# A change to a kernel

A Trainium2 kernel in raw Bass. Each change is traced through the code before it is run; then its result is given, and at the end why.

## The inputs

The reference program's inputs, by name, type and shape:

~~~text
x: float32 [3125, 256]
src: int32 [100000]
dst: int32 [100000]
node_type_24: int32 [3125]
L0_gnn_emb: float32 [24, 256]
L0_gnn_le_W1: float32 [1024, 512]
L0_gnn_le_b1: float32 [1024]
L0_gnn_ln_g: float32 [1024]
L0_gnn_ln_b: float32 [1024]
L0_gnn_le_W2: float32 [256, 1024]
L0_gnn_le_b2: float32 [256]
L0_gnn_W1: float32 [256, 256]
L0_gnn_al1: float32 [4, 64]
L0_gnn_ar1: float32 [4, 64]
L0_gnn_b1: float32 [256]
L0_gnn_W2: float32 [256, 256]
L0_gnn_al2: float32 [4, 64]
L0_gnn_ar2: float32 [4, 64]
L0_gnn_b2: float32 [256]
L0_ffn_gate_w: float32 [256, 8]
L0_ffn_gate_b: float32 [8]
L0_ffn_w1: float32 [8, 256, 1024]
L0_ffn_b1: float32 [8, 1024]
L0_ffn_w2: float32 [8, 1024, 256]
L0_ffn_b2: float32 [8, 256]
L1_gnn_W_w: float32 [256, 256]
L1_gnn_W_b: float32 [256]
L1_gnn_U_w: float32 [256, 256]
L1_gnn_U_b: float32 [256]
L1_gnn_V_w: float32 [256, 256]
L1_gnn_V_b: float32 [256]
L1_gnn_attn_l: float32 [256]
L1_gnn_attn_r: float32 [256]
L1_gnn_gamma: float32 [256]
L1_gnn_beta: float32 [256]
L1_ffn_W1: float32 [256, 1024]
L1_ffn_b1: float32 [1024]
L1_ffn_Wg: float32 [1024, 8]
L1_ffn_bg: float32 [8]
L1_ffn_Wd: float32 [8, 1024, 256]
L1_ffn_bd: float32 [8, 256]
~~~

## The kernel

This version passes the check below. Parts that the changes do not touch are left out, as marked.

~~~python
from contextlib import ExitStack
import numpy as np
import concourse.bass as bass
from concourse import mybir
F32 = mybir.dt.float32
BF16 = mybir.dt.bfloat16
I32 = mybir.dt.int32
U32 = mybir.dt.uint32
ALU = mybir.AluOpType
ACT = mybir.ActivationFunctionType
AX = mybir.AxisListType
ds = bass.ds
P = 128
N = 3125
D = 256
# ... lines 16 to 19 left out
EC = -(-E // P)
ET = 4
EG = ET * P
NG = (E + NB * (EG - 1)) // EG
UN = 4
NG = -(-NG // UN) * UN
GC = -(-NG // P)
H = 4
HD = D // H
HW = HD + 1
# ... lines 30 to 49 left out
CP = CG // 2
CW = 20
NL = 4
CK = NB * CW
SPAN = [(0, 8), (2, 12), (6, 16), (8, 20)]
FULL = ET - 1
# ... lines 56 to 59 left out
DC = 512
MT = P // H
# ... lines 62 to 67 left out
QC = QR + QM
QB = -(-N // 32)
NG4 = NB * QC
RR = 4
RING = 12
QP = 32
ST = 3 * QP
# ... lines 75 to 109 left out
    def sb(name, shape, dt=F32):
        return ctx.enter_context(nc.sbuf_tensor(stage + name, shape, dt))
    def ps(name, shape, dt=F32):
        return ctx.enter_context(nc.psum_tensor(stage + name, shape, dt))
# ... lines 114 to 120 left out
    def sem(name):
        sems.append(nc.alloc_semaphore(stage + name))
        return sems[-1]
# ... lines 124 to 143 left out
        self.nc, self.C, self.A, self.p = nc, C, A, p
# ... lines 145 to 229 left out
def stage_sort(nc, C, A):
    with ExitStack() as ctx:
        sb, ps, sem = alloc(nc, ctx, "sort_")
# ... lines 233 to 239 left out
        pair = [sb(f"pair{k}", [P, 2], I32) for k in range(2)]
# ... lines 241 to 325 left out
def stage_encode_count(nc, C, A):
    with ExitStack() as ctx:
        sb, ps, sem = alloc(nc, ctx, "encode_")
# ... lines 329 to 334 left out
        with ExitStack() as early:
# ... lines 336 to 343 left out
            hi = sb("hi", [CP, 2, EG], I32); d0 = sb("d0", [CP, 2]); rel = sb("rel", [CP, 2, EG]); low = sb("low", [CP, 2, EG]); key = sb("key", [CP, 2, EG])
# ... lines 345 to 365 left out
            with nc.Block(no_gpsimd_drain=True) as block:
                @block.sync
                def _(sp):
# ... lines 369 to 384 left out
                    for t, name in ((dsts, "dst"), (srcs, "src")):
                        rows = A[name][0:full * EC].rearrange("(p c) -> p c", c=EC)
# ... lines 387 to 578 left out
        sb, ps, sem = alloc(nc, ctx, "mix_")
        one = sb("one", [P, 1])
        xn = [sb(f"xn{k}", [P, D]) for k in range(2)]
        oh = [sb(f"ohl{k}", [P, ST]) for k in range(2)]
        xT = [sb(f"xT{k}", [P, KC * P]) for k in range(2)]
        ohT = [sb(f"ohlT{k}", [ST, P], BF16) for k in range(2)]
# ... lines 585 to 594 left out
        s_oh = sem("s_oh"); s_cnt = sem("s_cnt"); s_add = sem("s_add"); s_away = sem("s_away"); s_L = sem("s_L"); s_back = sem("s_back"); s_Lp = sem("s_Lp")
# ... lines 596 to 598 left out
        def own(g, j):
            lo, hi = SPAN[j]
# ... lines 601 to 606 left out
        def to_count(g, j):
            lo, hi = (0, CW) if j == FULL else SPAN[j]
# ... lines 609 to 636 left out
                def add(g):
                    at = v.value_load(d0i[0:1, g:g + 1], min_val=0, max_val=N - 1)
                    a = C.cnt[:, :, ds(at, CW)]
                    v.wait_ge(s_cnt, g + 1)
                    if g > 0:
                        v.wait_ge(s_add, g)
                    nc.vector.tensor_tensor(a, a, counted(g), ALU.add).then_inc(s_add, 1)
# ... lines 644 to 829 left out
def stage_scores(nc, C, layer):
    with ExitStack() as ctx:
        sb, ps, sem = alloc(nc, ctx, f"scores{layer}_")
# ... lines 833 to 840 left out
        with nc.Block(no_gpsimd_drain=True) as block:
            @block.sync
            def _(sp):
# ... lines 844 to 848 left out
                for c in range(2):
                    rows = C.rise_d[c * DC // P * H:(c + 1) * DC // P * H, :]
# ... lines 851 to 900 left out
def stage_attend_dense(nc, C, layer):
    with ExitStack() as ctx:
        sb, ps, sem = alloc(nc, ctx, f"dense{layer}_")
# ... lines 904 to 914 left out
        with nc.Block(no_gpsimd_drain=True) as block:
            @block.sync
            def _(sp):
                with when_near(C, sp, 1):
                    for c in range(2, NDC):
                        sp.wait_ge(s_used, c - 1)
                        rows = C.rise_d[c * (DC // P) * H:(c * (DC // P) + blocks(c)) * H, :]
# ... lines 922 to 948 left out
            def _(act):
                with when_near(C, act, 1):
# ... lines 951 to 957 left out
                    def keep(c):
                        for b in range(blocks(c)):
                            u = c * (DC // P) + b
                            rows = min(P, width(c) - b * P)
# ... lines 962 to 965 left out
                            for a in range(NQ):
                                lo, hi = a * MT, min(HW, (a + 1) * MT)
# ... lines 968 to 972 left out
            def _(pe):
                with when_near(C, pe, 1):
                    def turn(c, b):
                        u = c * (DC // P) + b
                        rows = min(P, width(c) - b * P)
# ... lines 978 to 984 left out
                    for c in range(NDC):
                        n = width(c)
                        for q in range(NB):
# ... lines 988 to 990 left out
                            for a in range(NQ):
                                lo = min(a * MT, HW - MT)
# ... lines 993 to 1002 left out
def stage_attend(nc, C, A, table, layer):
    with ExitStack() as ctx:
        sb, ps, sem = alloc(nc, ctx, f"attend{layer}_")
# ... lines 1006 to 1008 left out
        oh = [sb(f"oh{k}", [P, ET, P]) for k in range(2)]
        ohT = [sb(f"ohT{k}", [P, EG]) for k in range(2)]
# ... lines 1011 to 1023 left out
        s_use = sem("s_use"); s_init = sem("s_init"); s_sel = sem("s_sel"); s_go = sem("s_go")
# ... lines 1025 to 1031 left out
        with nc.Block(no_gpsimd_drain=True) as block:
# ... lines 1033 to 1171 left out
            def _(pe):
                with when_near(C, pe, 0):
# ... lines 1174 to 1191 left out
                    def expand(g, k, blk):
                        pe.wait_ge(s_em, g + 1)
                        for j in range(ET):
                            t = nc.tensor.matmul(p_ex[:, j, :], ohT[k % 2][:, j * P:j * P + P], C.em[:, ds(blk * 2 * H, 2 * H)], start=True, stop=True)
                        t.then_inc(s_ex, 1)
# ... lines 1197 to 1220 left out
def stage_between(nc, C, A):
    with ExitStack() as ctx:
        sb, ps, sem = alloc(nc, ctx, "between_")
# ... lines 1224 to 1230 left out
        s_t = sem("s_t"); s_tc = sem("s_tc"); s_f = sem("s_f"); s_row = sem("s_row")
# ... lines 1232 to 1300 left out
def stage_route(nc, C, A):
    with ExitStack() as ctx:
        sb, ps, sem = alloc(nc, ctx, "route_")
# ... lines 1304 to 1322 left out
        with nc.Block(no_gpsimd_drain=True) as block:
            @block.sync
            def _(sp):
# ... lines 1326 to 1330 left out
                rows = A["dst"][0:full * EC].rearrange("(p c) -> p c", c=EC)
# ... lines 1332 to 1357 left out
            def _(v):
# ... lines 1359 to 1471 left out
                v.wait_ge(s_nil, 2)
# ... lines 1473 to 1484 left out
            def _(act):
                for b in range(NB + 1):
# ... lines 1487 to 1489 left out
                    if b >= 1:
                        act.wait_ge(s_t, b)
                        if b >= 3:
                            act.wait_ge(s_l, b - 2)
                        nc.scalar.copy(xT[(b - 1) % 2][:, :], p_t[(b - 1) % 2][:, 0:KC * P]).then_inc(s_tc, 1)
# ... lines 1495 to 1497 left out
            def _(pe):
                pe.wait_ge(s_w, 48)
                def turn(b):
# ... lines 1501 to 1505 left out
                    t.then_inc(s_t, 1)
# ... lines 1507 to 1520 left out
                pe.wait_ge(s_nil, 2)
# ... lines 1522 to 1530 left out
def stage_experts(nc, C, A):
    with ExitStack() as ctx:
        sb, ps, sem = alloc(nc, ctx, "experts_")
# ... lines 1534 to 1541 left out
        s_t = sem("s_t"); s_tc = sem("s_tc"); s_h = sem("s_h"); s_hc = sem("s_hc")
# ... lines 1543 to 1553 left out
        s_base = sem("s_base"); s_q = sem("s_q"); s_cnt = sem("s_cnt"); s_b = sem("s_b"); s_tot = sem("s_tot")
# ... lines 1555 to 1559 left out
        with nc.Block(no_gpsimd_drain=True) as block:
# ... lines 1561 to 1585 left out
            def _(gp):
                nc.gpsimd.iota(basei[:, :], pattern=[[P // H, QN]], base=0, channel_multiplier=0).then_inc(s_base, 1)
                nc.gpsimd.iota(sloti[:, :], pattern=[[0, 1]], base=0, channel_multiplier=1).then_inc(s_base, 1)
                def load_x(e):
                    k = e % 2
                    if e >= 2:
                        gp.wait_ge(s_t, e - 1)
# ... lines 1593 to 1608 left out
            def _(v):
                nc.vector.memset(onesq[:, :], 1.0).then_inc(s_q, 1)
                def boundaries():
                    nc.vector.tensor_scalar(qi[:, :], dst[:, :], QP.bit_length() - 1, None, ALU.arith_shift_right).then_inc(s_b, 1)
                    v.wait_ge(s_b, 1)
                    nc.vector.tensor_copy(q0[:, :], qi[:, 0:1]).then_inc(s_b, 1)
                    v.wait_ge(s_b, 2)
                    nc.vector.tensor_scalar(rel[:, :], qi[:, :], q0[:, 0:1], None, ALU.subtract).then_inc(s_b, 1)
                    nc.vector.tensor_scalar(relb[:, :], C.iota[:, 0:QN + 1], q0[:, 0:1], None, ALU.subtract).then_inc(s_b, 1)
                    v.wait_ge(s_b, 3)
# ... lines 1619 to 1623 left out
                    nc.vector.tensor_tensor(dk[:, :], nk[:, 0:QK + 1], nk[:, 1:QK + 2], ALU.subtract).then_inc(s_b, 1)
                    v.wait_ge(s_b, 5)
                    for k in range(QK + 1):
                        nc.vector.tensor_scalar(term[k][:, :], relb[:, :], float(k), dk[:, k:k + 1], ALU.is_le, ALU.mult).then_inc(s_b, 1)
                    nc.vector.tensor_copy(below[:, QN + 1:QN + 2], nk[:, QK + 1:QK + 2]).then_inc(s_b, 1)
                    v.wait_ge(s_b, QK + 6)
                    for k in range(2, QK + 1):
                        nc.vector.tensor_tensor(term[k % 2][:, :], term[k % 2][:, :], term[k][:, :], ALU.add).then_inc(s_b, 1)
                    v.wait_ge(s_b, 2 * QK + 6)
# ... lines 1633 to 1719 left out
                for e in range(NE):
# ... lines 1721 to 1729 left out
                    for t in range(TS):
                        n, w = e * TS + t, wide[t]
# ... lines 1732 to 1737 left out
            def _(act):
                for e in range(NE):
                    act.wait_ge(s_t, e + 1)
                    nc.scalar.copy(xT[:, :, :], p_t[:, :, 0:CAP]).then_inc(s_tc, 1)
# ... lines 1742 to 1745 left out
            def _(pe):
                def turn(e):
# ... lines 1748 to 1751 left out
                    for t in range(TS):
                        w = wide[t]
                        for c in range(KC):
                            m = nc.tensor.transpose(p_t[:, c, t * P:t * P + w], xi[k][0:w, t, c * P:c * P + P], C.ident[0:w, 0:w])
                    m.then_inc(s_t, 1)
                def hidden(e):
# ... lines 1758 to 1761 left out
                    for c in range(FC):
# ... lines 1763 to 1768 left out
                        if n == FC - 2:
                            pe.wait_ge(s_q, 2)
                            pe.wait_ge(s_b, QK + 6)
                            nc.tensor.matmul(p_q[:, 0:QN + 2], onesq[:, :], below[:, :], start=True, stop=True).then_inc(s_tot, 1)
                def outputs(e):
# ... lines 1774 to 1777 left out
                    for t in range(TS):
                        n, w = e * TS + t, wide[t]
# ... lines 1780 to 1790 left out
def stage_gated_in(nc, C, A):
    with ExitStack() as ctx:
        sb, ps, sem = alloc(nc, ctx, "gated_in_")
        w3 = sb("w3", [P, KC, 3 * D]); b3 = sb("b3", [1, 3 * D]); al = sb("al", [P, D]); ar = sb("ar", [P, D]); onesS = sb("onesSg", [ST, P], BF16)
        b3S = sb("b3S", [ST, 3 * D], BF16); b3m = sb("b3m", [1, 3 * D], BF16); s_bs = sem("s_bs")
# ... lines 1796 to 1805 left out
        s_one = sem("s_one"); s_xn = sem("s_xn"); s_t = sem("s_t"); s_tc = sem("s_tc"); s_a = sem("s_a"); s_row = sem("s_row"); s_x = sem("s_x")
# ... lines 1807 to 1809 left out
        with nc.Block(no_gpsimd_drain=True) as block:
            @block.sync
            def _(sp):
# ... lines 1813 to 1820 left out
                def back(b, k):
                    sp.wait_ge(s_row, b * 4 + 4)
# ... lines 1823 to 1838 left out
            def _(gp):
                def split(b, k):
                    gp.wait_ge(s_row, b * 4 + 2)
# ... lines 1842 to 1856 left out
                for b in range(NB + late):
                    if b == late - 2:
# ... lines 1859 to 1865 left out
                        nc.gpsimd.tensor_copy(b3S[QP:QP + 1, :], b3[:, :]).then_inc(s_bs, 1)
# ... lines 1867 to 1869 left out
                        nc.gpsimd.tensor_copy(b3S[2 * QP:2 * QP + 1, :], b3[:, :]).then_inc(s_bs, 1)
# ... lines 1871 to 1875 left out
            def _(v):
# ... lines 1877 to 1888 left out
                def front(b, k):
# ... lines 1890 to 1892 left out
                    from_step(2, v, s_t, b, b - 1)
# ... lines 1894 to 1898 left out
                def back(b, k):
# ... lines 1900 to 1902 left out
                    nc.vector.tensor_tensor(row[k][:, 0:D], p_a[k][:, 0, 0:D], al[:, :], ALU.mult).then_inc(s_row, 1)
                    if not isinstance(b, int) or b >= 2:
                        v.wait_ge(s_sp, b * 5 - 5)
                    nc.vector.tensor_tensor(wf[k][:, :], p_a[k][:, 0, 0:D], ar[:, :], ALU.mult).then_inc(s_row, 1)
                    v.wait_ge(s_a, b * 2 + 2)
                    nc.vector.tensor_copy(us[k][:, :], p_a[k][:, 0, D:2 * D]).then_inc(s_row, 1)
                    nc.vector.tensor_copy(row[k][:, D:2 * D], p_a[k][:, 1, 0:D]).then_inc(s_row, 1)
# ... lines 1910 to 1920 left out
            def _(act):
                nc.scalar.copy(dlb[:, :].rearrange("p (b i j) -> p b i j", i=QC, j=H), C.dlq[:, :, :].rearrange("p (b j) i -> p b i j", j=H)).then_inc(s_db, 1)
                act.wait_ge(s_dT, 1)
                nc.scalar.copy(dlT[:, 0:NR - 1, :], p_d[:, 0:NR - 1, :]).then_inc(s_dc, 1)
                rest = NB * QC * H - (NR - 1) * P
                nc.scalar.copy(dlT[0:rest, NR - 1, :], p_d[0:rest, NR - 1, :]).then_inc(s_dc, 1)
# ... lines 1927 to 1929 left out
                def back(b, k):
                    act.wait_ge(s_t, b + 1)
                    if b >= 2:
                        act.wait_ge(s_a, b * 2 - 2)
                    nc.scalar.copy(xT[k][:, :], p_t[k][:, 0:KC * P]).then_inc(s_tc, 1)
# ... lines 1935 to 1940 left out
            def _(pe):
# ... lines 1942 to 1949 left out
                def turn(b, k):
# ... lines 1951 to 1953 left out
                    for c in range(KC):
                        t = nc.tensor.transpose(p_t[k][:, c * P:c * P + P], xn[k][:, c * P:c * P + P], C.ident[:, :])
                    t.then_inc(s_t, 1)
                def products(b, k):
                    pe.wait_ge(s_tc, b + 1)
                    if b >= 2:
                        pe.wait_ge(s_row, (b - 1) * 4)
                    for a, lo, w in ((0, 0, 2 * D), (1, 2 * D, D)):
                        for kc in range(KC):
                            nc.tensor.matmul(p_a[k][:, a, 0:w], xT[k][:, kc * P:kc * P + P], w3[:, kc, lo:lo + w], start=(kc == 0), stop=False)
                        nc.tensor.matmul(p_a[k][:, a, 0:w], onesS[:, :], b3S[:, lo:lo + w], start=False, stop=True).then_inc(s_a, 1)
# ... lines 1965 to 1967 left out
                        turn(b + 1, (b + 1) % 2)
                    products(b, b % 2)
def when_even(C, eng, want):
    return eng.If(eng.value_load(C.even[0:1, 0:1], min_val=0, max_val=1) == want)
def stage_strips(nc, C, A):
    with ExitStack() as ctx:
# ... lines 1974 to 1993 stand in the diff
        s_t2 = sem("s_t2"); s_tc = sem("s_tc"); s_h = sem("s_h"); s_he = sem("s_he"); s_l = sem("s_l"); s_lg = sem("s_lg")
        BS = QR + 1
        def strips(g):
            b, i = divmod(g, QC)
            return min(H, QB - b * H) if i < QR else 1 if i == QR else 0
        def wide(g):
            return H if g % QC < QR else 1
# ... lines 2001 to 2003 left out
        def arrived(g):
            return s_g[slot(g) % RING] if g % QC <= QR else s_gs
# ... lines 2006 to 2010 left out
        def landed(g):
            return 16 * sum(strips(n) for n in range(g + 1) if arrived(n) is arrived(g)) if g % QC <= QR else 16
        def rows(g):
            return G[slot(g) % RING][:, 0:wide(g), :] if g % QC <= QR else Gs[:, :, :]
        def each_step(group, tail):
            for g in range(NG4 + 3 * QC):
                if g < NG4:
# ... lines 2018 to 2022 left out
        with nc.Block(no_gpsimd_drain=True) as block:
            @block.sync
            def _(sp):
                with when_even(C, sp, 1):
                    def load_row(g):
                        if g >= RR:
                            sp.wait_ge(s_oT, g - RR + 1)
                        sp.dma_start(row[g % RR][:, :, :].rearrange("p j e -> p (j e)"),
                                     C.dlr_d[g * H:(g + 1) * H, :].rearrange("j e -> (j e)").partition_broadcast(ST)).then_inc(s_row[g % RR], 16)
                    def load_wr(b):
                        for s in range(3):
                            sp.dma_start(wrs[b % 3][s * QP:(s + 1) * QP, :, :],
                                         C.wr_d[s, b * P:(b + 1) * P, :].rearrange("(j p) d -> p j d", p=QP)).then_inc(s_wr[b % 3], 16)
# ... lines 2036 to 2038 left out
                    for g in range(2, RR):
# ... lines 2040 to 2051 left out
                    for g in range(RR, (NB + 3) * QC + 3):
                        if g < NG4:
                            load_row(g)
                        b, i = divmod(g - 5, QC)
                        if i == 0 and b + 2 < NB:
                            if b >= 1:
                                sp.wait_ge(s_b, b * QC)
# ... lines 2059 to 2062 left out
                        for e in range(NE):
                            if last_of(e) + 8 == g:
                                sp.wait_ge(s_use, last_of(e) + 1)
# ... lines 2066 to 2078 left out
            def _(gp):
                with when_even(C, gp, 1):
                    for g in range(NG4):
                        b, i = divmod(g, QC)
                        n = slot(g)
                        if n >= RING and i <= QR:
                            gp.wait_ge(s_use, last_user(n - RING) + 1)
                        for j in range(strips(g)):
                            index = C.ixq[:, b * H + j, i, 0:1] if i < QR else C.mixed[:, b, 0:1]
                            gp.indirect_dma_start(out=G[n % RING][:, j, :], out_offset=None, in_=C.tab3[:, :],
                                                  in_offset=bass.IndirectOffsetOnAxis(ap=index, axis=0)).then_inc(arrived(g), 16)
# ... lines 2090 to 2093 left out
            def _(v):
                with when_even(C, v, 1):
                    def masks(g):
                        b, i = divmod(g, QC)
                        v.wait_ge(s_row[g % RR], 16 * (g // RR + 1))
                        if g >= 2:
                            v.wait_ge(s_b, g - 1)
                        nc.vector.tensor_scalar(ohT[g % 2][:, :], row[g % RR][:, :, :].rearrange("p j e -> p (j e)"), ip[:, 0:1], None, ALU.is_equal).then_inc(s_oT, 1)
                        if g >= 4:
                            v.wait_ge(s_sg, g - 3)
                        nc.vector.tensor_tensor(oh[g % 4][:, :, :], C.iota[:, 0:QP].unsqueeze(1).broadcast_to([P, H, QP]),
                                                C.dlq[:, b * H:(b + 1) * H, i:i + 1].broadcast_to([P, H, QP]), ALU.is_equal).then_inc(s_oh, 1)
                    nc.vector.tensor_tensor(ipt[:, :], C.ident[0:ST, :], C.iota[0:ST, :], ALU.mult).then_inc(s_ip, 1)
                    v.wait_ge(s_ip, 1)
                    nc.vector.tensor_reduce(ip[:, :], ipt[:, :], AX.X, ALU.add).then_inc(s_ip, 1)
                    v.wait_ge(s_ip, 2)
# ... lines 2110 to 2130 stand in the diff
                            v.wait_ge(s_tot, 2 * b + 2)
                            nc.vector.reciprocal(den, den).then_inc(s_d, 1)
                            v.wait_ge(s_d, 4 * b + 1)
                            nc.vector.tensor_tensor(h, h, den, ALU.mult).then_inc(s_d, 1)
                            v.wait_ge(s_u[b % 2], 16 * (b // 2 + 1))
                            v.wait_ge(s_d, 4 * b + 2)
                            nc.vector.tensor_tensor(h, h, U[b % 2][:, :], ALU.add).then_inc(s_ur, 1)
# ... lines 2138 to 2164 left out
                            v.wait_ge(s_std2, b + 1)
                            nc.vector.reciprocal(rstd2[:, :], rstd2[:, :]).then_inc(s_n, 1)
                            v.wait_ge(s_n, b + 1)
                            if b >= 2:
                                v.wait_ge(s_t2, b - 1)
                            nc.vector.tensor_scalar(xn[b % 2][:, :], x, mv2[:, 0:1], rstd2[:, 0:1], ALU.subtract, ALU.mult).then_inc(s_xn, 1)
# ... lines 2171 to 2194 stand in the diff
                            if b >= 1:
                                act.wait_ge(s_q, 6 * b)
                            nc.scalar.copy(total[:, 0:D], p_sg[b % 2][:, 0:D]).then_inc(s_tot, 1)
                            nc.scalar.activation(total[:, D:2 * D], p_sg[b % 2][:, D:2 * D], ACT.Copy, bias=1e-6).then_inc(s_tot, 1)
                        if i == 2:
                            act.wait_ge(s_var, b + 1)
# ... lines 2201 to 2204 left out
                        if i == QC + 4:
# ... lines 2206 to 2208 left out
                            nc.scalar.copy(xT[:, :], p_tl).then_inc(s_tc, 1)
# ... lines 2210 to 2218 left out
                        if i == 2 * QC + 1:
# ... lines 2220 to 2222 left out
                            nc.scalar.copy(LT[:, :], p_h[:, 0:P]).then_inc(s_lt, 1)
                        if i == 2 * QC + 3:
# ... lines 2225 to 2227 left out
                            nc.scalar.copy(hrow[:, 0:512], p_h[:, 0:512]).then_inc(s_hr, 1)
                        if i == 2 * QC + 5:
                            act.wait_ge(s_tr, 2 * b + 2)
                            nc.scalar.copy(hrow[:, 512:F], p_h[:, 512:F]).then_inc(s_hr, 1)
                    each_step(group, tail)
            @block.tensor
            def _(pe):
                with when_even(C, pe, 1):
                    def expand(g):
                        b = g // QC
# ... lines 2238 to 2249 stand in the diff
                        pe.wait_ge(s_s, g + 1)
                        pe.wait_ge(s_oh, g + 1)
                        if i == 0 and b >= 2:
                            pe.wait_ge(s_tot, 2 * b - 2)
                        for j in range(H):
                            t = nc.tensor.matmul(p_sg[b % 2][j * QP:(j + 1) * QP, :], oh[g % 4][:, j, :], sv[g % 2][:, j % wide(g), :],
                                                 start=(i == 0), stop=(i == QC - 1), tile_position=(0, j * QP))
                        t.then_inc(s_sg, 1)
# ... lines 2258 to 2269 stand in the diff
                            if b >= 1:
                                pe.wait_ge(s_hr, 2 * b - 1)
                            for c in range(KC):
                                t = nc.tensor.transpose(p_tl[:, c * P:c * P + P], xn[b % 2][:, c * P:c * P + P], C.ident[:, :])
                            t.then_inc(s_t2, 1)
                        if QC + 5 <= i < QC + 8:
# ... lines 2276 to 2285 left out
                        if i == 2 * QC:
# ... lines 2287 to 2289 left out
                            for a in range(FC // H):
                                for j in range(H):
                                    q = a * H + j
                                    t = nc.tensor.matmul(p_h[j * QP:(j + 1) * QP, 0:P], wgp[:, q, :], HT[:, q * P:q * P + P],
                                                         start=(a == 0), stop=(a == FC // H - 1), tile_position=(0, j * QP))
                            t.then_inc(s_l4, 1)
                        if i == 2 * QC + 2:
                            pe.wait_ge(s_lt, b + 1)
                            nc.tensor.matmul(p_h[:, 512:512 + NE], LT[:, :], sel[:, :], start=True, stop=True).then_inc(s_l, 1)
                            for q in range(4):
                                t = nc.tensor.transpose(p_h[:, q * P:q * P + P], HT[:, q * P:q * P + P], C.ident[:, :])
                            t.then_inc(s_tr, 1)
                        if i == 2 * QC + 4:
                            pe.wait_ge(s_lg, b + 1)
# ... lines 2304 to 2311 stand in the diff
        sb, ps, sem = alloc(nc, ctx, "gated_")
        C.acc3 = C.Wd[:, 0:NB * 2 * D]; C.wr3 = sb("wr3", [P, NB * 3 * D], BF16)
        C.ix = sb("ixall", [P, NG * ET, 2], I32); C.dl = sb("dlall", [P, NG * ET])
        s_wr = sem("s_wr"); s_ix = sem("s_ix"); s_dl = sem("s_dl"); s_store = sem("s_store")
        G = [sb(f"G{k}", [P, ET, 2 * D]) for k in range(UN - 1)] + [C.Wd[:, NB * 2 * D:NB * 2 * D + ET * 2 * D].rearrange("p (c d) -> p c d", d=2 * D)]
        ohb = [sb(f"ohb{k}", [P, ET, P], BF16) for k in range(2)]
        oh = [sb(f"oh{k}", [P, ET, P]) for k in range(UN)]
        ohT = [sb(f"ohT{k}", [P, EG], BF16) for k in range(2)]
        tv = sb("tv", [P, ET, D])
        sv = [sb(f"sv{k}", [P, ET, 2 * D]) for k in range(2)]
        p_oT = [ps(f"p_oT{k}", [P, 1024], BF16) for k in range(2)]; p_b = [ps(f"p_b{k}", [P, ET, D]) for k in range(2)]
        p_sg = [ps(f"p_sg{k}", [P, 2 * D]) for k in range(2)]
        s_g = [sem(f"s_g{k}") for k in range(UN)]
        s_init = sem("s_init"); s_ohb = sem("s_ohb"); s_oh = sem("s_oh"); s_T = sem("s_T"); s_cp = sem("s_cp")
        s_b = sem("s_b"); s_t = sem("s_t"); s_s = sem("s_s"); s_use = sem("s_use"); s_sg = sem("s_sg"); s_acc = sem("s_acc")
        tables = Tables(nc, C, A, sb, sem, p_sg[0], [G[k][:, :, :].rearrange("p c d -> p (c d)") for k in range(3)])
# ... lines 2328 to 2339 left out
        with nc.Block(no_gpsimd_drain=True) as block:
            @block.sync
            def _(sp):
                with when_even(C, sp, 0):
                    wr = C.wr3[:, :].rearrange("p (b s d) -> p b s d", s=3, d=D)
                    for s in range(3):
                        sp.dma_start(wr[:, :, s, :], C.wr_d[s, :, :].rearrange("(b p) d -> p b d", p=P)).then_inc(s_wr, 16)
# ... lines 2347 to 2355 left out
            def _(gp):
                with when_even(C, gp, 0):
                    tables.gpsimd()
                    gp.wait_ge(s_ix, 16 * NG)
                    for g in range(NG):
                        if g >= UN:
                            gp.wait_ge(s_use, g - UN + 1)
# ... lines 2363 to 2366 left out
            def _(v):
                with when_even(C, v, 0):
# ... lines 2369 to 2377 left out
                    def one_hot(g, k):
                        from_step(2, v, s_T, g, g - 1)
                        from_step(2, v, s_oh, g, g - 1)
                        nc.vector.tensor_tensor(ohb[k % 2][:, :, :], C.iota[:, :].unsqueeze(1).broadcast_to([P, ET, P]),
                                                C.dl[:, ds(g * ET, ET)].unsqueeze(2).broadcast_to([P, ET, P]), ALU.is_equal).then_inc(s_ohb, 1)
                    def accumulate(g, k, blk):
                        a = C.acc3[:, ds(blk * 2 * D, 2 * D)]
                        v.wait_ge(s_sg, g + 1)
                        nc.vector.tensor_tensor(a, a, p_sg[k % 2][:, :], ALU.add).then_inc(s_acc, 1)
                        v.wait_ge(s_acc, g + 1)
                    def step(g, k):
                        v.wait_ge(s_g[k], (g - k) * 16 + 64)
                        v.wait_ge(s_b, g + 1)
                        from_step(1, v, s_s, g, g)
                        nc.vector.tensor_tensor(tv[:, :, :], G[k][:, :, 0:D], p_b[k % 2][:, :, :], ALU.add).then_inc(s_t, 1)
                        if exists(g + 2):
                            one_hot(g + 2, (k + 2) % UN)
                        v.wait_ge(s_s, g + 1)
                        nc.vector.tensor_tensor(sv[k % 2][:, :, 0:D], G[k][:, :, D:2 * D], sv[k % 2][:, :, D:2 * D], ALU.mult).then_inc(s_use, 1)
# ... lines 2397 to 2403 left out
            def _(act):
                with when_even(C, act, 0):
                    def columns(g, k):
                        act.wait_ge(s_T, g + 1)
                        from_step(2, act, s_b, g, g - 1)
                        nc.scalar.copy(ohT[k % 2][:, :], p_oT[k % 2][:, 0:EG]).then_inc(s_cp, 1)
                        from_step(UN, act, s_sg, g, g - UN + 1)
                        nc.scalar.copy(oh[k][:, :, :], ohb[k % 2][:, :, :]).then_inc(s_oh, 1)
                    def step(g, k):
                        act.wait_ge(s_t, g + 1)
                        from_step(2, act, s_sg, g, g - 1)
                        nc.scalar.activation(sv[k % 2][:, :, D:2 * D], tv[:, :, :], ACT.Sigmoid).then_inc(s_s, 1)
# ... lines 2416 to 2421 left out
            def _(pe):
                with when_even(C, pe, 0):
# ... lines 2424 to 2429 left out
                    def expand(g, k, blk):
                        pe.wait_ge(s_cp, g + 1)
                        from_step(2, pe, s_t, g, g - 1)
                        for j in range(ET):
                            for s in range(3):
                                t = nc.tensor.matmul(p_b[k % 2][:, j, :], ohT[k % 2][:, j * P:j * P + P],
                                                     C.wr3[:, ds(blk * 3 * D + s * D, D)], start=(s == 0), stop=(s == 2))
                        t.then_inc(s_b, 1)
                    def sums(g, k):
                        pe.wait_ge(s_use, g + 1)
                        pe.wait_ge(s_oh, g + 1)
                        from_step(2, pe, s_acc, g, g - 1)
                        for j in range(ET):
                            t = nc.tensor.matmul(p_sg[k % 2][:, :], oh[k][:, j, :], sv[k % 2][:, j, :], start=(j == 0), stop=(j == ET - 1))
                        t.then_inc(s_sg, 1)
                    def step(g, k):
                        if exists(g + 2):
                            transposes(g + 2, (k + 2) % UN)
                        if exists(g + 1):
                            expand(g + 1, (k + 1) % UN, block_of(pe, g + 1))
                        sums(g, k)
                    tables.tensor(pe)
                    pe.wait_ge(s_wr, 48)
                    transposes(0, 0)
                    transposes(1, 1)
                    expand(0, 0, block_of(pe, 0))
                    all_groups(pe, step)
def hidden_loops(nc, w1, b1, xT, HT, p_t, p_h, s_t, s_tc, s_h, s_hc, s_used):
# ... lines 2458 to 2467 left out
    def copy_x(act, b, k):
        act.wait_ge(s_t, b + 1)
        from_step(2, act, s_h, b, b * 2 - 2)
        nc.scalar.copy(xT[k % 2][:, :], p_t[k % 2][:, 0:KC * P]).then_inc(s_tc, 1)
# ... lines 2472 to 2480 left out
def stage_gate(nc, C, A):
    with ExitStack() as ctx:
        sb, ps, sem = alloc(nc, ctx, "gate_")
# ... lines 2484 to 2498 left out
        s_xn = sem("s_xn"); s_t = sem("s_t"); s_tc = sem("s_tc"); s_h = sem("s_h"); s_hc = sem("s_hc"); s_l = sem("s_l"); s_lc = sem("s_lc")
        s_wd = sem("s_wd")
        matmuls, copy_x, gelu = hidden_loops(nc, w1, b1, xT, HT, p_t, p_h, s_t, s_tc, s_h, s_hc, s_l)
        with nc.Block(no_gpsimd_drain=True) as block:
# ... lines 2503 to 2534 left out
            def _(v):
                with when_even(C, v, 0):
# ... lines 2537 to 2548 left out
                    def first_ln(c):
                        lo, hi = chunk(c)
                        for b in range(lo, hi):
                            raw(b, b * 4)
                        v.wait_ge(s_r, hi * 4)
                        nc.vector.tensor_scalar(rstd[:, lo:hi], mv3[:, lo:hi, 1], 1e-6, None, ALU.add).then_inc(s_var, 1)
# ... lines 2555 to 2566 left out
                    def second_ln(c):
                        lo, hi = chunk(c)
                        v.wait_ge(s_std, c + 1)
                        nc.vector.reciprocal(rstd[:, lo:hi], rstd[:, lo:hi]).then_inc(s_inv, 1)
                        v.wait_ge(s_inv, c + 1)
                        for b in range(lo, hi):
                            affine(b, b * 5)
                        v.wait_ge(s_q, hi * 5)
                        nc.vector.tensor_scalar(rstd2[:, lo:hi], mv23[:, lo:hi, 1], 1e-5, None, ALU.add).then_inc(s_var2, 1)
                    def ready(c):
                        lo, hi = chunk(c)
                        v.wait_ge(s_std2, c + 1)
                        nc.vector.reciprocal(rstd2[:, lo:hi], rstd2[:, lo:hi]).then_inc(s_inv2, 1)
                        v.wait_ge(s_inv2, c + 1)
                        for b in range(lo, hi):
# ... lines 2582 to 2598 left out
            def _(act):
                with when_even(C, act, 0):
                    def root(c):
                        lo, hi = chunk(c)
                        act.wait_ge(s_var, c + 1)
                        nc.scalar.activation(rstd[:, lo:hi], rstd[:, lo:hi], ACT.Sqrt).then_inc(s_std, 1)
                    def root2(c):
                        lo, hi = chunk(c)
                        act.wait_ge(s_var2, c + 1)
                        nc.scalar.activation(rstd2[:, lo:hi], rstd2[:, lo:hi], ACT.Sqrt).then_inc(s_std2, 1)
                    def rows(b):
                        for a in range(2):
                            act.wait_ge(s_tr, 2 * b + a + 1)
                            if a == 0 and b >= 1:
                                act.wait_ge(s_hd, 16 * b)
                            nc.scalar.copy(hrow[:, a * 512:(a + 1) * 512], p_r[:, :]).then_inc(s_hr, 1)
# ... lines 2615 to 2619 left out
                    for c in range(CHUNKS):
# ... lines 2621 to 2624 left out
                        for b in range(*chunk(c)):
# ... lines 2626 to 2628 left out
                            if b >= 1:
                                rows(b - 1)
                    rows(NB - 1)
            @block.tensor
            def _(pe):
                with when_even(C, pe, 0):
                    pe.wait_ge(s_wd, 64)
                    def front(b, k):
                        pe.wait_ge(s_xn, b + 1)
                        from_step(2, pe, s_tc, b, b - 1)
                        for c in range(KC):
                            t = nc.tensor.transpose(p_t[k][:, c * P:c * P + P], xf[:, b * D + c * P:b * D + c * P + P], C.ident[:, :])
                        t.then_inc(s_t, 1)
                    def gate(b, k):
# ... lines 2643 to 2646 left out
                        for a in range(2):
                            if 2 * b + a >= 1:
                                pe.wait_ge(s_hr, 2 * b + a)
                            for c in range(4):
                                q = a * 4 + c
                                t = nc.tensor.transpose(p_r[:, c * P:c * P + P], HT[k][:, q * P:q * P + P], C.ident[:, :])
# ... lines 2653 to 2663 left out
def stage_dense(nc, C, A, out):
    with ExitStack() as ctx:
        sb, ps, sem = alloc(nc, ctx, "dense_")
# ... lines 2667 to 2682 left out
        s_x = [sem(f"s_x{k}") for k in range(4)]; s_t = sem("s_t"); s_hc = sem("s_hc"); s_wt = sem("s_wt")
        s_y = sem("s_y"); s_yc = sem("s_yc"); s_fin = sem("s_fin"); s_yd = [sem(f"s_yd{k}") for k in range(2)]
        with nc.Block(no_gpsimd_drain=True) as block:
# ... lines 2686 to 2822 left out
            def _(act):
                act.wait_ge(s_ex0, 1)
                nc.scalar.activation(ex[:, :, :], ex[:, :, :], ACT.Exp).then_inc(s_e1, 1)
                for t in range(NT):
                    if t >= 2:
                        act.wait_ge(s_y, t - 1)
                    for a in range(2):
                        act.wait_ge(s_t, t * 2 + a + 1)
# ... lines 2831 to 2872 left out
    C = Consts()
    C.edge_rows = P * EC + P * QC
    def dram(name, shape, dt=F32):
        return nc.dram_tensor(name, shape, dt, kind="Internal").ap()
    C.edges = dram("edges_d", (C.edge_rows, 2), I32)
    C.gtab_d = dram("gtab_d", (2, GC * P), I32)
    C.tab1 = dram("tab1_d", (NP, TW))
    C.tab2 = dram("tab2_d", (NP, TW))
    C.tab3 = dram("tab3_d", (NP, 2 * D))
    C.rise_d = dram("rise_d", (NB * H, P))
    C.u_d = dram("u_d", (NP, D))
    C.wr_d = dram("wr_d", (3, NP, D), BF16)
    C.hx_d = dram("hx_d", (NP, F + D))
    C.dlr_d = dram("dlr_d", (NB * QC * H, P), BF16)
    C.agg_d = dram("agg_d", (NP, 2 * D))
    C.xa_d = dram("xa_d", (NP, D))
    C.ffn_out = dram("ffn_out_d", (NE * CAP, D))
    with ExitStack() as ctx:
        sb, ps, sem = alloc(nc, ctx)
        C.X = sb("X", [P, NB * D])
        C.ident = sb("ident", [P, P]); C.bigi = sb("bigi", [P, P], BF16); C.identb = sb("identb", [P, P], BF16); C.iota = sb("iota", [P, P]); C.lab = sb("lab", [P, NB])
        C.gofs = sb("gofs", [1, GC * P], I32); C.gblk = sb("gblk_r", [1, GC * P], I32)
        C.gblkb = sb("gblkb", [P, GC * P], I32); C.gbase = sb("gbase", [P, GC * P])
        C.kept = sb("kept", [P, NB]); C.back = sb("back", [P, NB], I32)
        C.unsorted = sb("unsorted", [P, 1], I32); C.even = sb("even", [P, 1], I32)
# ... lines 2898 to 2930 left out
        sb, ps, sem = alloc(nc, ctx)
        C.lg = sb("lg", [P, NB, NE])
# ... lines 2933 to 2979 left out
~~~

## The check

Each version is built for the chip and then run in the instruction-level simulator with its race detector on. The run must end, and the outputs must be finite and agree with the reference within bounds. A version can fail by a data race, a semaphore race, a deadlock, NaN or inf, wrong values, a read of memory that it has not written, or a refusal by the build. The simulator fills memory that was never written with NaN and refuses most reads of bytes that still belong to an earlier tile.

## Change 1, to the kernel above

~~~diff
--- before.py
+++ after.py
@@ -1974,20 +1974,20 @@
         sb, ps, sem = alloc(nc, ctx, "strips_")
         G = [C.Wd[:, k * FC * D:(k + 1) * FC * D].rearrange("p (h d) -> p h d", h=H) for k in range(NE)] + [sb(f"G{k}", [P, H, 2 * D]) for k in range(NE, RING)]
         row = [sb(f"row{k}", [ST, H, P], BF16) for k in range(RR)]; ipt = sb("ipt", [ST, P]); ip = sb("ip", [ST, 1])
-        oh = [sb(f"oh{k}", [P, H, QP]) for k in range(4)]; nil = sb("nil", [P, 2 * D], BF16)
+        oh = [sb(f"oh{k}", [P, H, QP]) for k in range(4)]
         ohT = [sb(f"ohT{k}", [ST, H * P], BF16) for k in range(2)]
-        tv = [sb(f"tv{k}", [P, H, D]) for k in range(2)]; wrs = [sb(f"wrs{k}", [ST, H, D], BF16) for k in range(3)]
+        wrs = [sb(f"wrs{k}", [ST, H, D], BF16) for k in range(3)]
         sv = [sb(f"sv{k}", [P, H, 2 * D]) for k in range(2)]
         total = sb("total", [P, 2 * D]); h = total[:, 0:D]; den = total[:, D:2 * D]; U = [sb(f"U{k}", [P, D]) for k in range(2)]
         gam = sb("gam", [P, D]); bet = sb("bet", [P, D]); w1 = sb("w1", [P, KC, F]); wgt = sb("wg", [P, FC, NE]); bg = sb("bg", [P, NE])
         b1 = sb("b1", [P, FC]); wgp = sb("wgp", [P, FC, QP]); sel = sb("sel", [P, NE]); LT = sb("LT", [P, P])
         st = sb("st", [P, 6]); mv = sb("mv", [P, 2]); rstd = sb("rstd", [P, 1]); st2 = sb("st2", [P, 6]); mv2 = sb("mv2", [P, 2]); rstd2 = sb("rstd2", [P, 1])
         xn = [sb(f"xn{k}", [P, D]) for k in range(2)]; xT = sb("xT", [P, KC * P]); HT = sb("HT", [P, F]); hrow = sb("hrow", [P, F])
-        p_b = ps("p_b", [P, H, D]); p_s = ps("p_s", [P, H, D])
+        p_b = [ps(f"p_b{k}", [P, H, D]) for k in range(2)]
         p_sg = [ps(f"p_sg{k}", [P, 2 * D]) for k in range(2)]; p_h = ps("p_h", [P, F]); p_tl = p_h[:, 0:KC * P]
         s_g = [sem(f"s_g{k}") for k in range(RING)]
         Gs = sb("Gs", [P, 1, 2 * D]); s_gs = sem("s_gs")
-        s_row = [sem(f"s_row{k}") for k in range(RR)]; s_ip = sem("s_ip"); s_wr = [sem(f"s_wr{k}") for k in range(3)]; s_oT = sem("s_oT"); s_nil = sem("s_nil"); s_oh = sem("s_oh"); s_b = sem("s_b"); s_t = sem("s_t")
+        s_row = [sem(f"s_row{k}") for k in range(RR)]; s_ip = sem("s_ip"); s_wr = [sem(f"s_wr{k}") for k in range(3)]; s_oT = sem("s_oT"); s_oh = sem("s_oh"); s_b = sem("s_b"); s_t = sem("s_t")
         s_s = sem("s_s"); s_s2 = sem("s_s2"); s_use = sem("s_use"); s_sg = sem("s_sg"); s_tot = sem("s_tot")
         s_u = [sem(f"s_u{k}") for k in range(2)]; s_w = sem("s_w"); s_wg = sem("s_wg"); s_l4 = sem("s_l4"); s_lt = sem("s_lt"); s_d = sem("s_d"); s_ur = sem("s_ur"); s_var = sem("s_var"); s_std = sem("s_std")
         s_q = sem("s_q"); s_var2 = sem("s_var2"); s_std2 = sem("s_std2"); s_n = sem("s_n"); s_xn = sem("s_xn"); s_tr = sem("s_tr"); s_hr = sem("s_hr"); s_hd = sem("s_hd"); s_xd = sem("s_xd"); s_Wd = sem("s_Wd")
@@ -2110,21 +2110,14 @@
                     for s in range(1, 3):
                         nc.vector.tensor_scalar(ip[s * QP:(s + 1) * QP, :], ip[s * QP:(s + 1) * QP, :], float(-s * QP), None, ALU.add).then_inc(s_ip, 1)
                     v.wait_ge(s_ip, 4)
-                    def add(g):
-                        v.wait_ge(arrived(g), landed(g))
-                        v.wait_ge(s_b, g + 1)
-                        if g >= 2:
-                            v.wait_ge(s_s, g - 1)
-                        nc.vector.tensor_tensor(tv[g % 2][:, 0:wide(g), :], rows(g)[:, :, 0:D], p_b[:, 0:wide(g), :], ALU.add).then_inc(s_t, 1)
                     def group(g):
-                        if g + 1 < NG4:
-                            add(g + 1)
                         if g + 2 < NG4:
                             masks(g + 2)
+                        v.wait_ge(arrived(g), landed(g))
                         v.wait_ge(s_s2, g + 1)
                         if g >= 2:
                             v.wait_ge(s_sg, g - 1)
-                        nc.vector.tensor_tensor(sv[g % 2][:, 0:wide(g), 0:D], rows(g)[:, :, D:2 * D], p_s[:, 0:wide(g), :], ALU.mult).then_inc(s_use, 1)
+                        nc.vector.tensor_tensor(sv[g % 2][:, 0:wide(g), 0:D], rows(g)[:, :, D:2 * D], p_b[g % 2][:, 0:wide(g), :], ALU.mult).then_inc(s_use, 1)
                     def tail(b, i):
                         x = C.X[:, b * D:(b + 1) * D]
                         if i == 1:
@@ -2171,24 +2164,21 @@
                         if i == 2 * QC + 3:
                             v.wait_ge(s_l, b + 1)
                             nc.vector.tensor_tensor(C.lg[:, b, :], p_h[:, 512:512 + NE], bg[:, :], ALU.add).then_inc(s_lg, 1)
-                    nc.vector.memset(nil[:, :], 0.0).then_inc(s_nil, 1)
                     masks(0)
                     masks(1)
                     nc.vector.memset(wgp[:, :, :], 0.0).then_inc(s_wg, 1)
                     nc.vector.tensor_reduce(sel[:, :], C.ident[:, :].rearrange("p (s e) -> p e s", e=QP)[:, 0:NE, :], AX.X, ALU.add).then_inc(s_wg, 1)
-                    add(0)
                     each_step(group, tail)
             @block.scalar
             def _(act):
                 with when_even(C, act, 1):
                     def group(g):
                         act.wait_ge(s_t, g + 1)
-                        if g >= 1:
-                            act.wait_ge(s_use, g)
-                        nc.scalar.activation(p_s[:, 0:wide(g), :], tv[g % 2][:, 0:wide(g), :], ACT.Sigmoid).then_inc(s_s2, 1)
                         if g >= 2:
                             act.wait_ge(s_sg, g - 1)
-                        nc.scalar.activation(sv[g % 2][:, 0:wide(g), D:2 * D], tv[g % 2][:, 0:wide(g), :], ACT.Sigmoid).then_inc(s_s, 1)
+                        nc.scalar.activation(sv[g % 2][:, 0:wide(g), D:2 * D], p_b[g % 2][:, 0:wide(g), :], ACT.Sigmoid).then_inc(s_s, 1)
+                        act.wait_ge(s_s, g + 1)
+                        nc.scalar.activation(p_b[g % 2][:, 0:wide(g), :], p_b[g % 2][:, 0:wide(g), :], ACT.Sigmoid).then_inc(s_s2, 1)
                     def tail(b, i):
                         if i == 0:
                             act.wait_ge(s_sg, (b + 1) * QC)
@@ -2238,12 +2228,20 @@
                         pe.wait_ge(s_oT, g + 1)
                         if g % QC == 0:
                             pe.wait_ge(s_wr[b % 3], 48 * (b // 3 + 1))
-                        if g >= 1:
-                            pe.wait_ge(s_t, g)
+                        if g >= 2:
+                            pe.wait_ge(s_use, g - 1)
+                            pe.wait_ge(s_s, g - 1)
+                        pair = 2 if wide(g) == H else 1
                         for j in range(H):
-                            t = nc.tensor.matmul(p_b[:, j % wide(g), :], ohT[g % 2][:, j * P:j * P + P], wrs[b % 3][:, j, :],
-                                                 start=(j < wide(g)), stop=(wide(g) == H or j == H - 1))
+                            t = nc.tensor.matmul(p_b[g % 2][:, j % wide(g), :], ohT[g % 2][:, j * P:j * P + P], wrs[b % 3][:, j, :],
+                                                 start=(j % pair == 0 if pair == 2 else j == 0), stop=False)
                         t.then_inc(s_b, 1)
+                    def gathered(g):
+                        pe.wait_ge(arrived(g), landed(g))
+                        for lo in range(0, wide(g), 2):
+                            hi = min(lo + 2, wide(g))
+                            t = nc.tensor.matmul(p_b[g % 2][:, lo:hi, :], C.ident[:, :], rows(g)[:, lo:hi, 0:D], start=False, stop=True)
+                        t.then_inc(s_t, 1)
                     def sums(g):
                         b, i = divmod(g, QC)
                         pe.wait_ge(s_use, g + 1)
@@ -2258,12 +2256,9 @@
                     def group(g):
                         if g + 2 < NG4:
                             expand(g + 2)
-                        if g == 1:
-                            pe.wait_ge(s_nil, 1)
-                        if 1 <= g % QC < 5:
-                            for n in range(4):
-                                nc.tensor.matmul(p_sg[g // QC % 2][:, :], nil[:, 0:P], nil[:, :], start=False, stop=False)
                         sums(g)
+                        if g + 2 < NG4:
+                            gathered(g + 2)
                     def tail(b, i):
                         if i == QC + 4:
                             pe.wait_ge(s_xn, b + 1)
@@ -2304,8 +2299,9 @@
                             for q in range(4, FC):
                                 t = nc.tensor.transpose(p_h[:, q * P:q * P + P], HT[:, q * P:q * P + P], C.ident[:, :])
                             t.then_inc(s_tr, 1)
-                    expand(0)
-                    expand(1)
+                    for g in range(2):
+                        expand(g)
+                        gathered(g)
                     each_step(group, tail)
 def stage_gated(nc, C, A):
     with ExitStack() as ctx:
~~~

### Trace

1. The diff, hunk by hunk.
 - Allocation: `nil`, `tv`, `p_s` and `s_nil` go; `p_b` becomes two tiles [P, H, D].
 - Vector: `add` goes; `group` waits on `arrived(g)` itself, and its multiply reads `p_b[g % 2]`.
 - Vector prologue: the memset of `nil` and `add(0)` go.
 - Scalar: `group` reads `p_b`, writes `sv`, then applies the sigmoid in place in `p_b`; the wait on `s_use` goes.
 - Tensor `expand`: new waits on `s_use` and `s_s`, new start flags, stop=False. New `gathered` adds the rows through `C.ident` and increments `s_t`.
 - Tensor `group`: the `nil` matmuls go; `gathered(g + 2)` follows `sums(g)`.
 - Tensor prologue: `gathered(0)` and `gathered(1)` are added.

2. Space. D is 256 and H is 4, so one `p_b` is 4*256*4 = 4096 bytes, two banks. Before: `p_b` 2, `p_s` 2, two `p_sg` of 2048 bytes 2, `p_h` 2 (its slices 0:512 and 512:F, with `range(4, FC)` transposed into the second half, give F = 1024). After: 4 + 2 + 2 = 8. All eight banks are used, as before. SBUF shrinks by `tv` and `nil`.

3. Start flags. Could a first write in a bank add onto stale data, or a second clear the first? For a wide group pair = 2: j = 0 starts bank 0 of the tile, j = 1 has start=False in columns 256 to 511 of that bank, j = 2 starts bank 1, j = 3 does not. The Trainium skill's PSUM page states that the first matmul's flag clears the bits of the whole 2 KiB bank over the written quadrants, and that a later one without it overwrites where the bit is clear. So j = 1 and j = 3 overwrite and set their bits. For wide(g) = 1, only j = 0 starts, and j = 1, 2, 3 add into columns 0:256. The sum is the intended one in both shapes.

4. `gathered`. lo = 0, 2: `p_b[g % 2][:, lo:hi, :]` is 512 fp32, exactly one bank, aligned to it. For wide 1 it is 256 columns. Bits are set by `expand`, so start=False adds. `C.ident` [P, P] fp32 is stationary and `rows(g)[:, lo:hi, 0:D]` fp32 moving; the identity copies each row to its own partition. The bf16 `expand` products and these fp32 ones meet only in the fp32 accumulator. K is 96 in `expand` and 128 here, both starting at partition 0, and matmuls complete in program order. The operands are legal.

5. Unwritten rows. N = 3125 gives QB = 98 and, with 128 rows per block, 25 blocks; the last has strips 98 - 96 = 2 of 4. Does contraction over partitions now spread an unwritten value from `rows(g)[:, 2:4, :]`? The slots of the ring have been filled by earlier wide groups, so the bytes are old finite rows; a slot last used by the one-wide mixed group still has older wide contents. Zero times finite is zero. The removed `add` read the same range.

6. Who signals arrival to whom. `gathered` waits `arrived(g)` at `landed(g)`, and the vector multiply has its own copy of that wait. `landed` counts every strip on that semaphore up to g. Could the next gather on the slot satisfy it early? The next one is issued only after `s_use` reaches `last_user(n - RING) + 1`, which is after the multiply of that group. No later increments are in flight, so the wait means what it says. For i > QR the wait is 16 on `s_gs`; the load of `Gs` stands in a line left out, and the vector used the same count.

7. Reuse of gathered bytes. PE now reads G too, while gp and the weight loads wait only on `s_use`. The chain: last `gathered` matmul increments `s_t`; scalar waits `s_t` >= g + 1, increments `s_s` and `s_s2`; vector waits `s_s2` >= g + 1 and increments `s_use`. So `s_use` = g + 1 implies that PE's read of group g has completed. The weight load into `C.Wd` behind `last_of(e) + 1` is covered by the same chain.

8. `p_b` ownership, g = 0, 2, 4 on tile 0. `expand(2)` waits `s_use` >= 1 and `s_s` >= 1: multiply 0 is done, and it followed `s_s2` >= 1, hence both activations. `expand(3)` waits for 2. Within the scalar engine, the first sigmoid reads the tile, `act.wait_ge(s_s, g + 1)` then holds the in-place one until it has finished. The in-place write is fp32 at equal addresses, [P, 4, 256]. The multiply has one PSUM input. While scalar works on tile 1, PE may write tile 0: separate banks. No collision remains.

9. `sv`, `ohT` and `oh`. Scalar's write of `sv[g % 2]` waits `s_sg` >= g - 1, so `sums(g - 2)` has read it; vector waits the same. `masks(g)` waits `s_b` >= g - 1, which is `expand(g - 2)` finished, since `s_b` still sits on the last `expand` matmul. The removed `add` took a wait on `s_b` with it; multiply 0 instead reaches PE through `s_t` and `s_s2`. `oh` keeps its `s_sg` wait.

10. Deadlock, opening. Vector runs masks(0), masks(1): `s_oT` = 2. PE runs expand(0), gathered(0), expand(1), gathered(1) as gathers land; `s_b` = 2, `s_t` = 2. Vector group 0: masks(2) needs `s_b` >= 1. Scalar group 0 needs `s_t` >= 1, gives `s_s2` = 1. Multiply 0 gives `s_use` = 1. PE group 0: expand(2) needs `s_oT` >= 3 and `s_use` >= 1; sums(0); gathered(2). No cycle.

11. Middle, g = 50. Vector masks(52) needs `s_b` >= 51 (expand(50), PE step 48) and `s_sg` >= 49 (sums(48), PE step 48). Scalar group 50 needs `s_t` >= 51, gathered(50), also PE step 48. PE step 50 needs multiply 50. Gathered(52) needs a gather whose slot's previous user is at least twelve groups back, long past. Last: PE steps NG4 - 2 and NG4 - 1 call neither `expand` nor `gathered`; vector ends at `s_use` = NG4.

12. Tails. Can `gathered` hold PE before a tail that the gather needs? Gathers wait on `s_use` alone, and only for the slot's previous user, at least twelve groups back. Scalar's `act.wait_ge(s_sg, (b + 1) * QC)` needs sums of the block's last group, which needs `s_use` and `s_s` of that group, both produced by `group`. PE's `s_tot` wait at i = 0 concerns block b - 2. The `each_step` body and some tail lines are left out, but PE's step still depends on vector's same step, as it did through `s_t`.

13. Removed `nil` matmuls. They added zeros into `p_sg` with start=False; nothing printed waits on them except through `s_nil`, also removed. `p_sg` still starts at i = 0 per column tile.

14. Weighing. No fault was followed to a failure. The riskiest new access is PE's read of the gathered slots and its reuse of `p_b[g % 2]`; both close on `pe.wait_ge(s_use, g - 1)` and the chain of step 7. The start flags follow the documented bit rule. The forecast is that the check is met, with the remaining doubt in the unprinted tail lines.

Verdict before the run: it passes the check (chance of passing: 86 in 100).

### Result

The version passed the check. It also gave the right result on a Trainium2 chip.

## Why change 1 passed

A near version failed with a data race:

~~~text
PsumBankConflict: PSUM bank conflict (core 0): Activation READ(strips_p_b0) and the earlier DVE READ(strips_p_b0) both use PSUM bank 0, partitions 0-31, and nothing orders them: the earlier instruction is DVE instruction #3696 and engine Activation is only synchronized with DVE instructions through #3688.
Prior Instruction I-31137 : DVE TensorTensor wait:S[strips_s_s2]>=1 out=[dt.float32@strips_sv0_set:[[2048, 128], [512, 4], [1, 256]]] in=[dt.float32@Wd_set+256:[[16384, 128], [512, 4], [1, 256]], dt.float32@strips_p_b0_set:[[1024, 128], [1, 1024]]] op=AluOpType.mult  update:S[strips_s_use]++1
[cut]
~~~

From that version to this one:

~~~diff
--- before.py
+++ after.py
@@ -2175,9 +2175,9 @@
                     def group(g):
                         act.wait_ge(s_t, g + 1)
-                        nc.scalar.activation(p_b[g % 2][:, 0:wide(g), :], p_b[g % 2][:, 0:wide(g), :], ACT.Sigmoid).then_inc(s_s2, 1)
                         if g >= 2:
                             act.wait_ge(s_sg, g - 1)
-                        act.wait_ge(s_s2, g + 1)
-                        nc.scalar.copy(sv[g % 2][:, 0:wide(g), D:2 * D], p_b[g % 2][:, 0:wide(g), :]).then_inc(s_s, 1)
+                        nc.scalar.activation(sv[g % 2][:, 0:wide(g), D:2 * D], p_b[g % 2][:, 0:wide(g), :], ACT.Sigmoid).then_inc(s_s, 1)
+                        act.wait_ge(s_s, g + 1)
+                        nc.scalar.activation(p_b[g % 2][:, 0:wide(g), :], p_b[g % 2][:, 0:wide(g), :], ACT.Sigmoid).then_inc(s_s2, 1)
                     def tail(b, i):
                         if i == 0:
~~~

The delicate place is the two accesses that the scalar engine makes to `p_b[g % 2]` in each group, beside the vector multiply that reads the same banks. The multiply is admitted by `v.wait_ge(s_s2, g + 1)`. In this version the only increment of `s_s2` sits on the in-place sigmoid, the engine's last access to that tile; `act.wait_ge(s_s, g + 1)` before it holds it until the first sigmoid has read the tile. So when the multiply starts, the scalar engine has finished with the tile.

In the near version the in-place sigmoid came first and raised `s_s2`, and `nc.scalar.copy(sv...)` then read `p_b` again. The message shows the outcome: DVE #3696, waiting for `S[strips_s_s2]>=1`, and an Activation read of `strips_p_b0` share bank 0 unordered. By the lines that differ, that read is the copy.

The rule, from the message and the Trainium skill's PSUM page, is that two engines must not be in one bank and quadrant at once, reads against reads included. The kernel before the change was safe because its second sigmoid read `tv` in SBUF and wrote `sv`, touching no PSUM.

The trace in hindsight. The forecast was right. Step 8 decided it: "it followed `s_s2` >= 1, hence both activations" is the order that the near version lacked, though the step does not name read against read as a collision. Step 13 has one false phrase: "nothing printed waits on them except through `s_nil`". The dependence ran the other way: the removed memset of `nil` raised `s_nil`, and the zero matmuls waited for it. The recounted waits of steps 8 to 11 agree with the code. Step 5 leaned on the left-out `slot`, and steps 6 and 12 on the left-out `Gs` load, `each_step` body and tail lines; the pass settles those doubts for the simulator, and the chip run gave the right result.

To carry over. When an SBUF intermediate is replaced by in-place work in PSUM, check that the semaphore admitting the next engine is raised by the previous engine's last access to that bank, reads included.
